# A change to a kernel

A Trainium2 kernel in Tile for eight cores. Each change is traced through the code before it is run; then its result is given, and at the end why.

## The inputs

From the reference program:

~~~python
kernel_name = 'mk_hybrid_d1_jaxref_r8_ef69be'
~~~

The reference program's inputs, by name, type and shape, before any split over the cores:

~~~text
L0_attn_a_hidden_states: bfloat16 [2, 1024, 256]
L0_attn_a_Wq: bfloat16 [256, 256]
L0_attn_a_bq: bfloat16 [256]
L0_attn_a_Wk: bfloat16 [256, 256]
L0_attn_a_bk: bfloat16 [256]
L0_attn_a_Wv: bfloat16 [256, 256]
L0_attn_a_bv: bfloat16 [256]
L0_attn_a_Wo: bfloat16 [256, 256]
L0_attn_a_bo: bfloat16 [256]
L0_attn_b_wq: bfloat16 [256, 256]
L0_attn_b_wk: bfloat16 [256, 64]
L0_attn_b_wv: bfloat16 [256, 64]
L0_attn_b_wo: bfloat16 [256, 256]
L0_ffn_w_gate: bfloat16 [256, 1024]
L0_ffn_w_up: bfloat16 [256, 1024]
L0_ffn_w_down: bfloat16 [1024, 256]
~~~

## The kernel

This version passes the check below.

~~~python
from contextlib import ExitStack, nullcontext
import ml_dtypes
import numpy as np
from concourse import bass, mybir
from concourse.libnrt import (
    PhysicalAddress,
    get_dma_mask_from_physical,
    logical_to_physical_core_id,
)
F32 = mybir.dt.float32
BF16 = mybir.dt.bfloat16
F16 = mybir.dt.float16
I32 = mybir.dt.int32
AF = mybir.ActivationFunctionType
OP = mybir.AluOpType
ENG = mybir.EngineType
P = 128
D = 256
H = 32
HD = 8
EPS = 1e-5
SCALE = 1.0 / float(np.sqrt(8.0))
GROUPS = [list(range(8))]
KVW = 208
def input_shard_spec():
    return {"L0_attn_a_hidden_states": ("core_a", None, None)}
def _peer(arm, rank):
    base = arm.logical - arm.logical % 8
    me = int(arm) % 128
    ph = logical_to_physical_core_id(base + rank, arm.node_id_4, trn_type="TRN2") % 128
    return PhysicalAddress.from_phys(ph), get_dma_mask_from_physical(me, ph)
def _split_engines(masks):
    n = 16 // len(masks)
    taken, out = 0, []
    for m in masks:
        free = [e for e in range(16) if (m & ~taken) >> e & 1][:n]
        assert len(free) == n
        s = sum(1 << e for e in free)
        taken |= s
        out.append(s)
    return out, n
def kernel(tc, ins, outs):
    nc = tc.nc
    V, A, G, T, S = nc.vector, nc.scalar, nc.gpsimd, nc.tensor, nc.sync
    x_in = ins["L0_attn_a_hidden_states"]
    out = outs[0]
    bf = ml_dtypes.bfloat16
    j = np.arange(P)[:, None]
    i = np.arange(P)[None, :]
    eye = np.eye(P, dtype=np.float32)
    negd0 = np.where(j < i, -1e10, 0.0).astype(np.float32)
    keep0 = (j >= i).astype(np.float32)
    keep1 = (j < i).astype(np.float32)
    c_tab = nc.inline_tensor(np.concatenate([eye, negd0, keep0, keep1], axis=1).astype(bf), name="ctab")
    c_eyeh = nc.inline_tensor(eye.astype(np.float16), name="eyeh")
    keepw = np.stack([keep1 if (k % 4) > 0 else np.ones_like(keep1) for k in range(8)]).astype(bf)
    c_keepw = nc.inline_tensor(keepw, name="keepw")
    blk = (np.arange(P)[:, None] // HD == np.arange(16)[None, :]).astype(bf)
    c_blk = nc.inline_tensor(blk, name="blk")
    jrow = np.tile(np.repeat(3 - np.arange(4), 64), 2).reshape(1, 512)
    c_j = nc.inline_tensor(np.ascontiguousarray(np.broadcast_to(jrow, (P, 512)).astype(np.int32)), name="jtab")
    with ExitStack() as es:
        cp = es.enter_context(tc.sbuf_pool(name="const", bufs=1))
        wp = es.enter_context(tc.sbuf_pool(name="work", bufs=2))
        pp = es.enter_context(tc.sbuf_pool(name="probs", bufs=4))
        ps_s = es.enter_context(tc.psum_pool(name="ps_s", bufs=2))
        ps_m = es.enter_context(tc.psum_pool(name="ps_m", bufs=2))
        ps_pv = es.enter_context(tc.psum_pool(name="ps_pv", bufs=2))
        pid = S.partition_id()
        xt = cp.tile([P, 8, D], BF16, name="xt")
        xrows = x_in[0]
        def load_x(s):
            base = ((pid + s) % 4) * 256
            S.dma_start(
                out=xt[:, 2 * s : 2 * s + 2, :],
                in_=xrows[bass.ds(base, 256), :].rearrange("(t p) f -> p t f", p=P),
            )
        def load_w(eng, name, cols):
            t = cp.tile([P, 2, cols], BF16, name="w_" + name)
            eng.dma_start(out=t[:], in_=ins[name].rearrange("(k p) c -> p k c", p=P))
            return t
        def load_col(eng, name):
            t = cp.tile([P, 2], BF16, name="c_" + name)
            with nc.allow_non_contiguous_dma(reason="bias columns"):
                eng.dma_start(out=t[:], in_=ins[name].rearrange("(k p) -> p k", p=P))
            return t
        def load_row(eng, name):
            t = cp.tile([P, D], BF16, name="r_" + name)
            eng.dma_start(out=t[:], in_=ins[name][:].partition_broadcast(P))
            return t
        blkm = cp.tile([P, 16], BF16, name="blkm")
        A.dma_start(out=blkm[:], in_=c_blk[:, :])
        wq = load_w(A, "L0_attn_a_Wq", D)
        load_x(0)
        identh_t = cp.tile([P, P], F16, name="identh")
        S.dma_start(out=identh_t[:], in_=c_eyeh[:, :])
        identh = identh_t[:]
        wk = load_w(S, "L0_attn_a_Wk", D)
        bqc = load_col(S, "L0_attn_a_bq")
        bkc = load_col(S, "L0_attn_a_bk")
        wv = load_w(S, "L0_attn_a_Wv", D)
        bvb = load_row(S, "L0_attn_a_bv")
        load_x(1)
        load_x(2)
        load_x(3)
        xh = cp.tile([64, 4, D], BF16, name="xh")
        S.dma_start(out=xh[:], in_=xrows[bass.ds((pid % 4) * 256, 256), :].rearrange("(a p) f -> p a f", p=64))
        bob = load_row(S, "L0_attn_a_bo")
        wg = load_w(S, "L0_ffn_w_gate", 1024)
        wu = load_w(S, "L0_ffn_w_up", 1024)
        wd = cp.tile([P, 2, 4, D], BF16, name="wd")
        S.dma_start(out=wd[:], in_=ins["L0_ffn_w_down"].rearrange("(g p j) c -> p g j c", g=2, p=P))
        jt = cp.tile([P, 512], I32, name="jt")
        S.dma_start(out=jt[:], in_=c_j[:, :])
        wqb0 = load_w(S, "L0_attn_b_wq", D)
        wkb0 = load_w(S, "L0_attn_b_wk", 64)
        wvb = load_w(S, "L0_attn_b_wv", 64)
        ct = cp.tile([P, 4, P], BF16, name="ct")
        S.dma_start(out=ct[:], in_=c_tab[:, :].rearrange("p (a f) -> p a f", a=4))
        ident, nd0, kp0, kp1 = (ct[:, a, :] for a in range(4))
        kpw_t = cp.tile([P, P], BF16, name="kpw_t")
        S.dma_start(out=kpw_t[:], in_=c_keepw[bass.ds(pid, 1), :, :].rearrange("o p f -> (o p) f"))
        woh = cp.tile([P, 2, D], BF16, name="woh")
        wobh = cp.tile([P, 2, D], BF16, name="wobh")
        woa_v = ins["L0_attn_a_Wo"].rearrange("(k i d) n -> i k d n", i=2, d=8)
        wob_v = ins["L0_attn_b_wo"].rearrange("(v c i d) n -> c i v d n", v=8, c=2, i=2)
        for i2 in range(2):
            for c2 in range(2):
                S.dma_start(out=woh[c2 * 64 : c2 * 64 + 64, i2, :], in_=woa_v[i2, c2 * 8 : c2 * 8 + 8])
                S.dma_start(out=wobh[c2 * 64 : c2 * 64 + 64, i2, :], in_=wob_v[c2, i2])
        mhalf = cp.tile([P, 1], F32, name="mhalf")
        G.memset(mhalf[:], -0.5)
        epst = cp.tile([P, 1], F32, name="epst")
        V.memset(epst[:], EPS)
        warm = cp.tile([P, 1], F32, name="warm")
        A.activation(warm[:], epst[:], AF.Sqrt)
        msk = cp.tile([P, 16, 64], BF16, name="msk")
        V.tensor_copy(msk[:], blkm[:].unsqueeze(2).to_broadcast([P, 16, 64]))
        def evac_T(src, n=P, dst=None, tag="xnT"):
            pst = ps_m.tile([P, 2, P], F16, name="ps_t", tag="m")
            for c in range(2):
                T.transpose(pst[:, c, :], src[:, c * P : (c + 1) * P], identh)
            if dst is None:
                dst = wp.tile([P, 2, n], F16, name="xT", tag=tag + str(n))[:]
            V.tensor_copy(dst, pst[:, :, 0:n])
            return dst
        xn_pad = [cp.tile([P, D], F16, name="xn_pad%d" % k) for k in range(3)]
        cT_pad = [cp.tile([P, 192], F16, name="cT_pad%d" % k) for k in range(2)]
        hb_pad = [cp.tile([P, 9 * 64], BF16, name="hb_pad%d" % k) for k in range(2)]
        turn = {"xn": 0, "cT": 0, "hb": 0}
        def padded(kind, tiles):
            turn[kind] += 1
            return tiles[turn[kind] % len(tiles)]
        def stats(xa, n):
            st = wp.tile([n, 6], F32, name="st", tag="st")
            V.bn_stats(st[:], xa)
            mv = wp.tile([n, 2], F32, name="mv", tag="mv")
            V.bn_aggr(mv[:], st[:])
            return mv
        def rstd_pool(mv, n):
            ve = wp.tile([n, 1], F32, name="ve", tag="ve")
            V.tensor_scalar(ve[:], mv[:, 1:2], EPS, None, OP.add)
            r = wp.tile([n, 1], F32, name="r", tag="r")
            G.tensor_tensor(r[:], ve[:], mhalf[0:n, :], OP.pow)
            return r
        def rstd_act(mv, n):
            sd = wp.tile([n, 1], F32, name="sd", tag="sd")
            A.activation(sd[:], mv[:, 1:2], AF.Sqrt, bias=epst[:])
            r = wp.tile([n, 1], F32, name="ra", tag="ra")
            V.reciprocal(r[:], sd[:])
            return r
        def normed(xa, mv, r, n):
            xn = wp.tile([P, D], F16, name="xn", tag="xn") if n == P else padded("xn", xn_pad)
            V.tensor_scalar(xn[0:n], xa, mv[:, 0:1], r[:], OP.subtract, OP.mult)
            return xn[:]
        KT = [cp.tile([P, 8, P], BF16, name="KT%d" % c) for c in range(2)]
        VA = cp.tile([P, 8, H, 9], BF16, name="VA")
        QB = [[cp.tile([P, 16, P], BF16, name="QB%d%d" % (h, c)) for c in range(2)] for h in range(2)]
        xbo = cp.tile([64, 4, D], F32, name="xbo")
        def expand_q(dst, q, tok):
            V.tensor_tensor(dst[:, :, tok], q[:, tok].unsqueeze(1).to_broadcast([P, 16, 64]), msk[:], OP.mult)
        HALF = (slice(0, 64), slice(64, P))
        def proj_q(t, xnT, c, eng):
            psq = ps_m.tile([P, P], F32, name="psq", tag="m")
            for kt in range(2):
                T.matmul(psq[:], wq[:, kt, c * P : (c + 1) * P], xnT[:, kt, :], start=kt == 0, stop=kt == 1)
            qs = wp.tile([P, P], BF16, name="qs", tag="qs")
            if eng is A:
                A.activation(qs[:], psq[:], AF.Identity, bias=bqf[:, c : c + 1])
            else:
                V.tensor_scalar(qs[:], psq[:], bqf[:, c : c + 1], None, OP.add)
            return qs
        def proj_k(t, xnT, cs):
            psk = ps_m.tile([P, 2, P], F32, name="psk", tag="m")
            for c in cs:
                for kt in range(2):
                    T.matmul(psk[:, c, :], wk[:, kt, c * P : (c + 1) * P], xnT[:, kt, :],
                             start=kt == 0, stop=kt == 1)
                V.tensor_scalar(KT[c][:, t, :], psk[:, c, :], bkf[:, c : c + 1], None, OP.add)
        def proj_v(t, xnT):
            psv = ps_m.tile([P, D], F32, name="psv", tag="m")
            for kt in range(2):
                T.matmul(psv[:], xnT[:, kt, :], wv[:, kt, :], start=kt == 0, stop=kt == 1)
            V.tensor_tensor(VA[:, t, :, 0:8], psv[:].rearrange("p (h d) -> p h d", d=8),
                            bvb[:].rearrange("p (h d) -> p h d", d=8), OP.add)
        bqf = cp.tile([P, 2], F32, name="bqf")
        bkf = cp.tile([P, 2], F32, name="bkf")
        def scores(u):
            sp = ps_s.tile([P, 1024], F32, name="sp", tag="s")
            neg = u["neg"]
            for b in range(2):
                q = u["q"](b)
                dst = sp[:, b * 512 : b * 512 + 512]
                if len(q.shape) == 3:
                    qdst = dst.rearrange("p (h t) -> p h t", h=q.shape[1])
                else:
                    qdst = dst.rearrange("p (v h t) -> p v h t", v=q.shape[1], h=q.shape[2])
                T.matmul(qdst, u["kt"], q, start=True, stop=neg is None)
                if neg is not None:
                    T.matmul(dst.rearrange("p (h t) -> p h t", t=64), ident,
                             neg.unsqueeze(1).to_broadcast([P, 8, 64]), start=False, stop=True)
            u["pr"] = pp.tile([P, 1024], BF16, name="pr", tag="p")
            A.activation(u["pr"][:], sp[:], AF.Exp, scale=SCALE)
            if u["keep"] is not None:
                pr3 = u["pr"][:].rearrange("p (h t) -> p h t", t=64)
                V.tensor_tensor(pr3, pr3, u["keep"].unsqueeze(1).to_broadcast([P, 16, 64]), OP.mult)
        def weigh(u):
            for k in range(8):
                T.matmul(u["out"](k), u["pr"][:, k * P : (k + 1) * P], u["v"](k),
                         start=u["first"] and k == 0, stop=u["last"], skip_group_check=True)
        pending = []
        chains = []
        def advance():
            room = 520
            for ch in list(chains):
                if ch not in chains:
                    continue
                for _ in range(2 if ch["urgent"] else 1):
                    if ch["cost"] is not None and ch["cost"] <= room:
                        room -= ch["cost"]
                        ch["cost"] = next(ch["gen"], None)
                if ch["cost"] is None:
                    chains.remove(ch)
        def finish(*names):
            for ch in list(chains) if names else chains[::-1]:
                if not names or ch["name"] in names:
                    for _ in ch["gen"]:
                        pass
                    chains.remove(ch)
        def push(u, lag=2):
            if u is not None:
                scores(u)
                pending.append(u)
            while len(pending) > (lag if u is not None else 0):
                w = pending.pop(0)
                weigh(w)
                if w["after"] is not None:
                    name, gen, urgent = w["after"]()
                    chains.append(dict(name=name, gen=gen, urgent=urgent, cost=0))
            if u is not None:
                advance()
            else:
                finish()
        def attn_out(parts, w, xres):
            rl = wp.tile([P, 16], F32, name="rlh", tag="rlh")
            cx = wp.tile([P, 16, 8], F16, name="cxh", tag="cxh")
            for sl, pv in parts:
                V.reciprocal(rl[sl, :], pv[:, :, 8])
            for sl, pv in parts:
                V.tensor_tensor(cx[sl], pv[:, :, 0:8], rl[sl, :].unsqueeze(2).to_broadcast([pv.shape[0], 16, 8]), OP.mult)
            yield 70
            pst = ps_m.tile([P, P], F16, name="ps_c", tag="m")
            T.transpose(pst[:], cx[:].rearrange("p h d -> p (h d)"), identh)
            cT = padded("cT", cT_pad)
            V.tensor_copy(cT[:, 0:P], pst[:])
            yield 260
            pso = ps_m.tile([P, D], F32, name="pso", tag="m")
            for i2 in range(2):
                T.matmul(pso[:], cT[:, i2 * 64 : i2 * 64 + P], w[:, i2, :], start=i2 == 0, stop=i2 == 1)
            x1 = wp.tile([64, D], F32, name="x1", tag="x1", bufs=4)
            V.tensor_tensor(x1[:], pso[0:64], xres, OP.add)
            return x1
        def ln_T(x1, dst=None):
            mv = stats(x1, 64)
            r = rstd_pool(mv, 64)
            xn = normed(x1, mv, r, 64)
            yield 0
            yield 0
            yield 130
            return evac_T(xn, 64, dst)
        wg4 = wg[:].rearrange("p k (g q j) -> p k g j q", g=2, j=4)
        wu4 = wu[:].rearrange("p k (g q j) -> p k g j q", g=2, j=4)
        def ffn(x1, dst, silu=False):
            hT = yield from ln_T(x1)
            pg = ps_m.tile([P, 2, 4, 64], F32, name="pg", tag="m")
            pu = ps_m.tile([P, 2, 4, 64], F32, name="pu", tag="m")
            fl = lambda t: t[:].rearrange("p g j q -> p (g j q)")
            new = lambda name, dt=F32: wp.tile([P, 2, 4, 64], dt, name=name, tag=name)
            ga = new("ga")
            for dst_ps, w4 in ((pg, wg4), (pu, wu4)):
                for g in range(2):
                    yield 260
                    for jj in range(4):
                        for kt in range(2):
                            T.matmul(dst_ps[:, g, jj, :], w4[:, kt, g, jj, :], hT[:, kt, :],
                                     start=kt == 0, stop=kt == 1)
                if dst_ps is pg:
                    if silu:
                        A.activation(fl(ga), fl(pg), AF.Silu)
                    else:
                        th = new("th")
                        A.activation(fl(th), fl(pg), AF.Tanh, scale=0.5)
                        V.scalar_tensor_tensor(fl(ga), fl(th), 1.0, fl(pg), OP.add, OP.mult)
            hh = new("hh")
            V.tensor_tensor(fl(hh), fl(ga), fl(pu), OP.mult)
            ke = new("ke", I32)
            V.scalar_tensor_tensor(fl(ke), fl(hh).bitcast(I32), 0x7FFFFFFC, jt[:], OP.bitwise_and, OP.bitwise_or)
            kf = ke[:].bitcast(F32)
            mx = wp.tile([P, 2, 2, 64], F32, name="mx", tag="mx")
            V.tensor_tensor(mx[:], kf[:, :, 0:2, :], kf[:, :, 2:4, :], OP.max)
            mn = wp.tile([P, 2, 2, 64], F32, name="mn", tag="mn")
            V.tensor_tensor(mn[:], kf[:, :, 0:2, :], kf[:, :, 2:4, :], OP.min)
            lo = wp.tile([P, 3, 2, 64], F32, name="lo", tag="lo")
            V.tensor_tensor(lo[:, 0], mx[:, :, 0, :], mx[:, :, 1, :], OP.min)
            V.tensor_tensor(lo[:, 1], mn[:, :, 0, :], mn[:, :, 1, :], OP.max)
            V.tensor_tensor(lo[:, 2], lo[:, 0], lo[:, 1], OP.max)
            mk = new("mk")
            V.tensor_tensor(mk[:], kf, lo[:, 2].unsqueeze(2).to_broadcast([P, 2, 4, 64]), OP.is_ge)
            hb = padded("hb", hb_pad)
            V.tensor_tensor(hb[:, 0:512], fl(hh), fl(mk), OP.mult)
            for _ in range(5):
                yield 0
            pd = ps_m.tile([P, D], F32, name="pd", tag="m")
            for m in range(8):
                if m % 2 == 0:
                    yield 260
                T.matmul(pd[:], hb[:, m * 64 : m * 64 + P], wd[:, m // 4, m % 4, :], start=m == 0, stop=m == 7)
            if silu:
                V.tensor_tensor(dst, pd[0:64], x1, OP.add)
            else:
                V.scalar_tensor_tensor(dst, pd[0:64], 0.5, x1, OP.mult, OP.add)
        mv0 = stats(xt[:, 0, :], P)
        r0 = rstd_act(mv0, P)
        xT0 = evac_T(normed(xt[:, 0, :], mv0, r0, P), P)
        mv1 = stats(xt[:, 1, :], P)
        r1 = rstd_act(mv1, P)
        V.tensor_copy(bqf[:], bqc[:])
        V.tensor_copy(bkf[:], bkc[:])
        for c in range(2):
            qs0 = proj_q(0, xT0, c, A)
            proj_k(0, xT0, (c,))
            expand_q(QB[0][c], qs0, HALF[0])
            expand_q(QB[0][c], qs0, HALF[1])
        V.memset(VA[:, 0, :, 8:9], 1.0)
        proj_v(0, xT0)
        V.memset(VA[:, 1:8, :, 8:9], 1.0)
        tile_T = {}
        def prep(t):
            mv, r = (mv1, r1) if t == 1 else (None, None)
            if mv is None:
                mv = stats(xt[:, t, :], P)
                r = rstd_pool(mv, P)
            xT = evac_T(normed(xt[:, t, :], mv, r, P), P, tag="xnT1" if t == 1 else "xnT")
            tile_T[t] = xT
            proj_k(t, xT, (0, 1))
            proj_v(t, xT)
        prep(1)
        wqb = cp.tile([P, 2, 2, P], BF16, name="wqb")
        wkb = cp.tile([P, 2, P], BF16, name="wkb")
        kv_own = [cp.tile([P, KVW], BF16, name="kv_own%d" % h) for h in range(2)]
        kv_in = [cp.tile([P, 3, KVW], BF16, name="kv_in%d" % h) for h in range(2)]
        x2 = cp.tile([64, 4, D], F32, name="x2")
        XT2 = [cp.tile([P, 2, P], F16, name="XT2_%d" % h) for h in range(2)]
        QB2 = [[cp.tile([P, 16, P], BF16, name="QC%d%d" % (h, c)) for c in range(2)] for h in range(2)]
        gath = [cp.tile([64, 8, D], BF16, name="gath%d" % k) for k in range(4)]
        def prep_rest():
            for k in range(4):
                G.tensor_tensor(xbo[:, k, :], xh[:, k, :], bob[0:64, :], OP.add)
            for kt in range(2):
                for t in range(2):
                    G.tensor_copy(
                        wqb[:, kt, t, :].rearrange("p (i v d) -> p i v d", i=2, d=8),
                        wqb0[:, kt, :].rearrange("p (v t i d) -> p t i v d", t=2, i=2, d=8)[:, t],
                    )
            for u in range(2):
                G.tensor_copy(wkb[:, :, u * 64 : u * 64 + 64], wkb0[:])
            for h in range(2):
                G.memset(kv_own[h][:], 1.0)
            for k in range(3):
                G.memset(xn_pad[k][64:P, :], 0.0)
            for k in range(2):
                G.memset(cT_pad[k][:, P:], 0.0)
                G.memset(hb_pad[k][:, 512:], 0.0)
            for gt in gath:
                G.memset(gt[:], 0.0)
        def exchange_kv(h):
            with tc.collective(replica_groups=GROUPS, shared_outs=[kv_in[h][:]], sems=1, alternate_barrier_sems=True) as cc:
                for arm in tc.SwitchCoreId([ENG.Pool], n=128):
                    me = arm.logical % 8
                    b, r = me // 4, me % 4
                    peers = [(s, _peer(arm, b * 4 + (r - s) % 4)) for s in (1, 2, 3)]
                    masks, n = _split_engines([m for _, (_, m) in peers])
                    cc.remote_dma_fused([
                        bass.RemoteDMATransfer(
                            dma_engine_mask=mk, srcs=[kv_own[h][:]],
                            dsts=[bass.Dst(kv_in[h][:, s - 1, :], rid=pa.rid, pnc=pa.pnc, write_sem=cc.sems[0].sem)],
                            alu_op=bass.HOSTGEN_ALU_COPY,
                        )
                        for (s, (pa, _)), mk in zip(peers, masks)
                    ])
                cc.wait_inc(cc.sems[0], 3 * n, acquire=[kv_in[h][:]])
        def send_out(h, src):
            with tc.collective(replica_groups=GROUPS, shared_outs=[gath[h][:]], sems=1, alternate_barrier_sems=True) as cc:
                for arm in tc.SwitchCoreId([ENG.Pool], n=128):
                    me = arm.logical % 8
                    pa, mask = _peer(arm, 0)
                    cc.remote_dma_fused([
                        bass.RemoteDMATransfer(
                            dma_engine_mask=mask, srcs=[src],
                            dsts=[bass.Dst(gath[h][:, me, :], rid=pa.rid, pnc=pa.pnc, write_sem=cc.sems[0].sem)],
                            alu_op=bass.HOSTGEN_ALU_COPY,
                        )
                    ])
                    if me == 0:
                        base = arm.logical - me
                        n = 0
                        for rr in range(8):
                            phs = logical_to_physical_core_id(base + rr, arm.node_id_4, trn_type="TRN2") % 128
                            n += bin(get_dma_mask_from_physical(phs, int(arm) % 128)).count("1")
                        cc.wait_inc(cc.sems[0], n, acquire=[gath[h][:]])
            ov = out[:, :, :].flatten().rearrange("(k p f) -> p k f", k=8, p=256)
            S.dma_start(out=ov[h * 64 : h * 64 + 64], in_=gath[h][:])
        def kv_b(h):
            xT = XT2[h]
            ps = ps_m.tile([P, 512], F32, name="pskv", tag="m")
            for kt in range(2):
                T.matmul(ps[:, 0:P], wkb[:, kt, :], xT[:, kt, :], start=kt == 0, stop=kt == 1)
            for kt in range(2):
                T.matmul(ps[:, P : P + 64], xT[:, kt, :], wvb[:, kt, :], start=kt == 0, stop=kt == 1)
            V.tensor_copy(kv_own[h][:, 0:P], ps[:, 0:P])
            V.tensor_copy(kv_own[h][:, P : P + 72].rearrange("p (v e) -> p v e", e=9)[:, :, 0:8],
                          ps[:, P : P + 64].rearrange("p (v d) -> p v d", d=8))
            exchange_kv(h)
        def q_b(k):
            h, tok = k // 2, HALF[k % 2]
            psq = ps_m.tile([P, 2, 64], F32, name="psq2", tag="m")
            for c in range(2):
                for kt in range(2):
                    T.matmul(psq[:, c, :], wqb[:, kt, c, :], XT2[h][:, kt, tok], start=kt == 0, stop=kt == 1)
            qs = wp.tile([P, 2, 64], BF16, name="qs2", tag="qs2")
            V.tensor_copy(qs[:], psq[:])
            for c in range(2):
                V.tensor_tensor(QB2[h][c][:, :, tok], qs[:, c, :].unsqueeze(1).to_broadcast([P, 16, 64]), msk[:], OP.mult)
        def units_a(k, t, pv):
            h, tok = k // 2, HALF[k % 2]
            for c in range(2):
                yield dict(
                    q=lambda b, c=c: QB[h][c][:, b * 8 : b * 8 + 8, tok],
                    kt=KT[c][:, t, :],
                    v=lambda j, c=c: VA[:, t, c * 16 + 2 * j : c * 16 + 2 * j + 2, :].rearrange("p h e -> p (h e)"),
                    out=lambda j, c=c: pv[:, c * 8 + j, :],
                    first=t == 0 and c == 0, last=t == 7, neg=None, keep=None,
                    after=(lambda: (("a", k), after_a(k, pv), k == 3)) if t == 7 and c == 1 else None,
                )
        def after_a(k, pv):
            h, tok = k // 2, HALF[k % 2]
            x1 = yield from attn_out([(HALF[0], pv[0:64, :, 0:9]), (HALF[1], pv[64:P, :, 9:18])], woh, xbo[:, k, :])
            yield from ffn(x1[:], x2[:, k, :])
            yield from ln_T(x2[:, k, :], XT2[h][:, :, tok])
            if k % 2 == 1:
                yield 200
                finish(("a", k - 1))
                kv_b(h)
            yield 130
            q_b(k)
        def new_pv():
            return ps_pv.tile([P, 16, 18], F32, name="pv", tag="pv")
        pva = [new_pv(), new_pv()]
        for t in range(4):
            prep(t + 2)
            for k in range(2):
                for u in units_a(k, t, pva[k]):
                    push(u)
        prep(6)
        prep(7)
        prep_rest()
        for k in range(2):
            if k == 1:
                for c in range(2):
                    qs1 = proj_q(1, tile_T[1], c, V)
                    expand_q(QB[1][c], qs1, HALF[0])
                    expand_q(QB[1][c], qs1, HALF[1])
            for t in range(4, 8):
                for u in units_a(k, t, pva[k]):
                    push(u)
        for k in range(2, 4):
            pv = new_pv()
            for t in range(8):
                for u in units_a(k, t, pv):
                    push(u)
        pvb = [ps_pv.tile([P, 2, 16, 9], F32, name="pvb%d" % h, tag="pv") for h in range(2)]
        def units_b(k, kh, slot, first, last):
            h, tok = k // 2, HALF[k % 2]
            src = kv_own[kh][:] if slot == 0 else kv_in[kh][:, slot - 1, :]
            va = src[:, P : P + 72].rearrange("p (v e) -> p v e", e=9)
            keep = None
            if slot == 0 and kh <= h:
                keep = (kp0 if kh == h else kp1)[:, tok]
            elif slot == 3 and h == 0 and kh == 1:
                keep = kpw_t[:, tok]
            neg = None
            if k == 0 and kh == 0 and slot == 0:
                neg, keep = nd0[:, tok], None
            for c in range(2):
                qv = QB2[h][c][:].rearrange("p (i v) t -> p v i t", i=2)
                yield dict(
                    q=lambda b, qv=qv: qv[:, b * 4 : b * 4 + 4, :, tok],
                    kt=src[:, 0:P], v=lambda j: va[:, j, :],
                    out=lambda j, c=c: pvb[h][:, k % 2, c * 8 + j, :],
                    first=first and c == 0, last=last, neg=neg, keep=keep,
                    after=(lambda: (("b", k), after_b(k), k == 2)) if last and c == 1 else None,
                )
        def after_b(k):
            x3 = yield from attn_out([(slice(0, P), pvb[k // 2][:, k % 2])], wobh, x2[:, k, :])
            ob = wp.tile([64, D], BF16, name="ob", tag="ob")
            yield from ffn(x3[:], ob[:], silu=k == 3)
            send_out(k, ob[:])
        started = set()
        for k, kh in ((0, 0), (1, 0), (2, 0), (0, 1), (1, 1), (2, 1), (3, 0), (3, 1)):
            for n, slot in enumerate((1, 2, 3, 0) if kh == 0 else (0, 1, 2, 3)):
                finish(("a", k), ("a", 0), ("a", 1))
                if kh == 1:
                    finish(("a", 2), ("a", 3))
                for u in units_b(k, kh, slot, k // 2 not in started, kh == 1 and n == 3):
                    push(u)
                started.add(k // 2)
        push(None)
~~~

## The check

Each version is built for the chip and then run in the instruction-level simulator with its race detector on. The run must end, and the outputs must be finite and agree with the reference within bounds. A version can fail by a data race, a semaphore race, a deadlock, NaN or inf, wrong values, a read of memory that it has not written, or a refusal by the build. The simulator fills memory that was never written with NaN and refuses most reads of bytes that still belong to an earlier tile. Tile gives a tile its slot at its first write; tiles of one tag take their slots in the order in which the code first writes them, while other ready work may be reordered; a deadlock over slots is found when the kernel is built.

## Change 1, to the kernel above

~~~diff
--- before.py
+++ after.py
@@ -231,16 +231,18 @@
         pending = []
         chains = []
         def advance():
-            room = 520
+            room = 420
             for ch in list(chains):
                 if ch not in chains:
                     continue
-                for _ in range(2 if ch["urgent"] else 1):
-                    if ch["cost"] is not None and ch["cost"] <= room:
-                        room -= ch["cost"]
-                        ch["cost"] = next(ch["gen"], None)
-                if ch["cost"] is None:
-                    chains.remove(ch)
+                ch["wait"] -= 1
+                if ch["wait"] <= 0 and (ch["cost"] <= room or ch["urgent"]):
+                    room -= ch["cost"]
+                    step = next(ch["gen"], None)
+                    if step is None:
+                        chains.remove(ch)
+                    else:
+                        ch["wait"], ch["cost"] = step
         def finish(*names):
             for ch in list(chains) if names else chains[::-1]:
                 if not names or ch["name"] in names:
@@ -256,7 +258,7 @@
                 weigh(w)
                 if w["after"] is not None:
                     name, gen, urgent = w["after"]()
-                    chains.append(dict(name=name, gen=gen, urgent=urgent, cost=0))
+                    chains.append(dict(name=name, gen=gen(urgent), urgent=urgent, cost=0, wait=0))
             if u is not None:
                 advance()
             else:
@@ -268,12 +270,12 @@
                 V.reciprocal(rl[sl, :], pv[:, :, 8])
             for sl, pv in parts:
                 V.tensor_tensor(cx[sl], pv[:, :, 0:8], rl[sl, :].unsqueeze(2).to_broadcast([pv.shape[0], 16, 8]), OP.mult)
-            yield 70
+            yield 2, 70
             pst = ps_m.tile([P, P], F16, name="ps_c", tag="m")
             T.transpose(pst[:], cx[:].rearrange("p h d -> p (h d)"), identh)
             cT = padded("cT", cT_pad)
             V.tensor_copy(cT[:, 0:P], pst[:])
-            yield 260
+            yield 1, 260
             pso = ps_m.tile([P, D], F32, name="pso", tag="m")
             for i2 in range(2):
                 T.matmul(pso[:], cT[:, i2 * 64 : i2 * 64 + P], w[:, i2, :], start=i2 == 0, stop=i2 == 1)
@@ -284,13 +286,11 @@
             mv = stats(x1, 64)
             r = rstd_pool(mv, 64)
             xn = normed(x1, mv, r, 64)
-            yield 0
-            yield 0
-            yield 130
+            yield 4, 130
             return evac_T(xn, 64, dst)
         wg4 = wg[:].rearrange("p k (g q j) -> p k g j q", g=2, j=4)
         wu4 = wu[:].rearrange("p k (g q j) -> p k g j q", g=2, j=4)
-        def ffn(x1, dst, silu=False):
+        def ffn(x1, dst, silu=False, urgent=False):
             hT = yield from ln_T(x1)
             pg = ps_m.tile([P, 2, 4, 64], F32, name="pg", tag="m")
             pu = ps_m.tile([P, 2, 4, 64], F32, name="pu", tag="m")
@@ -299,7 +299,8 @@
             ga = new("ga")
             for dst_ps, w4 in ((pg, wg4), (pu, wu4)):
                 for g in range(2):
-                    yield 260
+                    if not urgent or (dst_ps is pg and g == 0):
+                        yield 1, 260
                     for jj in range(4):
                         for kt in range(2):
                             T.matmul(dst_ps[:, g, jj, :], w4[:, kt, g, jj, :], hT[:, kt, :],
@@ -328,12 +329,11 @@
             V.tensor_tensor(mk[:], kf, lo[:, 2].unsqueeze(2).to_broadcast([P, 2, 4, 64]), OP.is_ge)
             hb = padded("hb", hb_pad)
             V.tensor_tensor(hb[:, 0:512], fl(hh), fl(mk), OP.mult)
-            for _ in range(5):
-                yield 0
+            yield 6, 0
             pd = ps_m.tile([P, D], F32, name="pd", tag="m")
             for m in range(8):
-                if m % 2 == 0:
-                    yield 260
+                if m % 2 == 0 and m > 0 and not urgent:
+                    yield 1, 260
                 T.matmul(pd[:], hb[:, m * 64 : m * 64 + P], wd[:, m // 4, m % 4, :], start=m == 0, stop=m == 7)
             if silu:
                 V.tensor_tensor(dst, pd[0:64], x1, OP.add)
@@ -460,18 +460,18 @@
                     v=lambda j, c=c: VA[:, t, c * 16 + 2 * j : c * 16 + 2 * j + 2, :].rearrange("p h e -> p (h e)"),
                     out=lambda j, c=c: pv[:, c * 8 + j, :],
                     first=t == 0 and c == 0, last=t == 7, neg=None, keep=None,
-                    after=(lambda: (("a", k), after_a(k, pv), k == 3)) if t == 7 and c == 1 else None,
+                    after=(lambda: (("a", k), lambda urgent: after_a(k, pv, urgent), k == 3)) if t == 7 and c == 1 else None,
                 )
-        def after_a(k, pv):
+        def after_a(k, pv, urgent):
             h, tok = k // 2, HALF[k % 2]
             x1 = yield from attn_out([(HALF[0], pv[0:64, :, 0:9]), (HALF[1], pv[64:P, :, 9:18])], woh, xbo[:, k, :])
-            yield from ffn(x1[:], x2[:, k, :])
+            yield from ffn(x1[:], x2[:, k, :], urgent=urgent)
             yield from ln_T(x2[:, k, :], XT2[h][:, :, tok])
             if k % 2 == 1:
-                yield 200
+                yield 1, 200
                 finish(("a", k - 1))
                 kv_b(h)
-            yield 130
+            yield 1, 130
             q_b(k)
         def new_pv():
             return ps_pv.tile([P, 16, 18], F32, name="pv", tag="pv")
@@ -484,6 +484,7 @@
         prep(6)
         prep(7)
         prep_rest()
+        es.enter_context(tc.manual_schedule(engines={ENG.PE, ENG.Activation}))
         for k in range(2):
             if k == 1:
                 for c in range(2):
@@ -518,12 +519,12 @@
                     kt=src[:, 0:P], v=lambda j: va[:, j, :],
                     out=lambda j, c=c: pvb[h][:, k % 2, c * 8 + j, :],
                     first=first and c == 0, last=last, neg=neg, keep=keep,
-                    after=(lambda: (("b", k), after_b(k), k == 2)) if last and c == 1 else None,
+                    after=(lambda: (("b", k), lambda urgent: after_b(k, urgent), k == 2)) if last and c == 1 else None,
                 )
-        def after_b(k):
+        def after_b(k, urgent):
             x3 = yield from attn_out([(slice(0, P), pvb[k // 2][:, k % 2])], wobh, x2[:, k, :])
             ob = wp.tile([64, D], BF16, name="ob", tag="ob")
-            yield from ffn(x3[:], ob[:], silu=k == 3)
+            yield from ffn(x3[:], ob[:], silu=k == 3, urgent=urgent)
             send_out(k, ob[:])
         started = set()
         for k, kh in ((0, 0), (1, 0), (2, 0), (0, 1), (1, 1), (2, 1), (3, 0), (3, 1)):
~~~

### Trace

**Step 1, the diff in order.**
- `advance()`: `room` goes from 520 to 420. Each chain now carries a `wait` counted in advances, takes at most one step per advance, and urgent chains step whatever the room.
- `push`: the generator is built as `gen(urgent)`, with `cost=0, wait=0`.
- `attn_out`, `ln_T`: yields become pairs (2,70), (1,260), (4,130). Tag "m" tiles `ps_c`, `pso`, `ps_t` are touched.
- `ffn`: takes a new `urgent` argument. pg/pu yields are (1,260) and are dropped, except the first, when urgent. The five zero yields plus the yield at m=0 become (6,0), and pd yields stay before m=2,4,6 unless urgent. Tag "m" tiles are `pg`, `pu`, `pd`.
- `units_a`, `after_a`, `units_b`, `after_b`: lambdas take `urgent`; k==3 (a) and k==2 (b) are urgent.
- `tc.manual_schedule(engines={ENG.PE, ENG.Activation})` is entered after `prep_rest()`.

**Step 2, plumbing.** Does every yield now unpack into two values? `ch["wait"], ch["cost"] = step` receives pairs from `attn_out`, `ln_T`, `ffn` and `after_a`, and no bare number is left. `finish` drains with `for _ in ch["gen"]`, which ignores values. `w["after"]()` returns (name, lambda, bool), and `gen(urgent)` gives the generator. This closes.

**Step 3, late binding.** Could `lambda urgent: after_a(k, pv, urgent)` see a later k? `k` and `pv` are parameters of `units_a`, so each call has its own, and `after_b(k, urgent)` is alike. Closed by `def units_a(k, t, pv)`.

**Step 4, what tag "m" holds.** `ps_m` has `bufs=2`; `pg` is 2·4·64·4 = 2048 bytes, one bank. With `ps_s` (2 × 4096 bytes, four banks) and `ps_pv` (two banks), all eight banks are taken, so exactly two "m" slots exist. A non-urgent chain can stop with a slot open at three places: pg between g=0 and g=1, pu between g=0 and g=1, and pd from m=0,1 until m=6,7. `ps_c`, `pso`, `ps_t` and `psq2` open and close inside one step.

Under manual scheduling, PE takes its instructions in the order in which the code writes them. The question is whether two chains stand open while a third tile is first written. Its PE instruction would then precede the matmuls that close the other two. Before the change, PE work of an open tile could be moved ahead of a stalled transpose.

**Step 5, one chain alone.** Counting from its first advance as 1: start 1, `ps_c` 3, `pso` 4, `ps_t` 8, pg 9 and 10, pu 11 and 12, pd 18 to 21. An a-chain goes on with `ps_t` 25, then `q_b` 26 (even k) or `kv_b` 26 and `q_b` 27 (odd k). A unit pushed at n is weighed at n+2 because `lag=2`.

**Step 6, the a-chains.** Call the first push of k=1, t=4 number 1.
- a0 starts at 2, a1 at 10, a2 at 26, a3 at 42.
- a0: pg 10, 11; pu 12, 13; pd 19 to 22 (the first pd step costs 0).
- a1: `ps_c` 12 (70 fits in 420−260=160), `pso` blocked at 13 and done at 14, `ps_t` 18, pg g=0 at 19. From 20 to 22 a0 spends 260, so 260 > 160 blocks a1; pg g=1 follows at 23.
- During 19 to 22 both slots are open, but a2 starts only at 26 and no third tile is written.
- a1 pu 24, 25, pd 31 to 34. a2 `ps_c` 28, `ps_t` 33, pg 35, 36, pu 37, 38. a1 `ps_t` 38, `kv_b(0)` 39, `q_b(1)` 40. Each has one other slot to use.
- a3 is urgent: `ps_c` 44 and `pso` 45 beside a2's pd (44 to 47), which is two slots. Its pg and pu run whole at 50, pd whole at 56, and `kv_b(1)` at 61.

The a-phase is free of the cycle.

**Step 7, data readiness of b.** Units b start at push 41, after `q_b(0)` at 27 and `q_b(1)` at 40, and the `finish` calls force a2 and a3 where needed. kh==1 starts at 65, after a3 ends near 62. `kv_in` is covered by `acquire=[kv_in[h][:]]`. No gap shows.

**Step 8, the b-chains.** Eight pushes per (k, kh) pair: (0,1) is 65–72, (1,1) 73–80, (2,1) 81–88, (3,0) 89–96. So b0 starts at 74, b1 at 82, b2 (urgent) at 90.
- b0: `ps_c` 76, `pso` 77, `ps_t` 81, pg 82, 83, pu 84, 85, then (6,0) leads to 91.
- b1: `ps_c` 84, `pso` blocked at 85 and done at 86, `ps_t` 90.
- Push 90: b1 takes 130, room 290; b2 starts, yields (2,70).
- Push 91: b0 runs pd m=0,1 at cost 0 and opens one slot. b1 has 260 ≤ 420, runs pg g=0 and opens the other. b2's wait falls to 1.
- Push 92: b0 spends 260 on m=2,3, with pd still open. b1 finds 260 > 160 and pg stays open. b2's wait reaches 0 and 70 ≤ 160, so it writes `T.transpose(pst[:], cx[:]...)` into a new "m" tile `ps_c`.

Both slots are held. pd is freed only after m=6,7 (push 94) and the V read; pg only after g=1 (push 95) and the Tanh and `scalar_tensor_tensor` reads. All those matmuls stand behind the transpose on PE. The `finish` calls of these pushes name only "a" chains, so nothing drains b0 or b1 before it.

**Step 9, other places.** Activation order: `pg`'s Tanh is issued after pg g=1, so it cannot free pg early. The final `finish()` runs later and is not reached. `padded("hb", ...)` reuse is tracked by tile dependencies and causes no earlier failure.

**Step 10, forecast.** The transpose at push 92 waits for an "m" slot that only later PE matmuls can free, with PE held to code order. This rests on `manual_schedule` keeping that order, which its `engines` argument indicates. No earlier fault was found. The build should report a deadlock over slots.

Verdict before the run: it deadlocks (chance of passing: 8 in 100).

### Result

The version deadlocked.

~~~text
concourse.bass_interp.DeadlockException: Deadlock detected!
Tile ps_c_2846 (needed by I-2847, InstMatmult from kernel.py::275) is waiting for a slot of tag 'm' of pool 'ps_m' (bufs=2); all of that tag's slots are held by pd_2820, pg_2800.
If the tiles on a line above must be live at the same time, raise bufs= for their tag or give some of them another tag.
Core 0, ins I-2848, InstTensorCopy from kernel.py::277 deadlocked waiting for instruction I-2847, InstMatmult from kernel.py::275 to complete in instruction I-2848
Core 0, ins I-2850, InstMatmult from kernel.py::218 deadlocked waiting for instruction I-2847, InstMatmult from kernel.py::275 to start in instruction I-2850
Core 0, ins I-2851, InstMatmult from kernel.py::218 deadlocked waiting for instruction I-2850, InstMatmult from kernel.py::218 to start in instruction I-2851
Core 0, ins I-2853, InstActivation from kernel.py::223 deadlocked waiting for instruction I-2851, InstMatmult from kernel.py::218 to complete in instruction I-2853
Core 0, ins I-2853, InstActivation from kernel.py::223 deadlocked waiting for instruction I-2850, InstMatmult from kernel.py::218 to complete in instruction I-2853
Core 0, ins I-2854, InstMatmult from kernel.py::229 deadlocked waiting for instruction I-2851, InstMatmult from kernel.py::218 to start in instruction I-2854
Core 0, ins I-2855, InstMatmult from kernel.py::229 deadlocked waiting for instruction I-2854, InstMatmult from kernel.py::229 to start in instruction I-2855
Core 0, ins I-2856, InstMatmult from kernel.py::229 deadlocked waiting for instruction I-2854, InstMatmult from kernel.py::229 to start in instruction I-2856
Core 0, ins I-2857, InstMatmult from kernel.py::229 deadlocked waiting for instruction I-2854, InstMatmult fro
~~~

## Trying a fix

Step 8 found this: `ps_c_2846`, written by I-2847, is b2's transpose; `pd_2820` is b0's, `pg_2800` b1's. A repair must let only one chain pause with an "m" tile open. `hb_pad` needs a third tile, since `finish()` then runs b3 and b2 before b1's `pd`.

~~~diff
--- before.py
+++ after.py
@@ -147,5 +147,5 @@
         xn_pad = [cp.tile([P, D], F16, name="xn_pad%d" % k) for k in range(3)]
         cT_pad = [cp.tile([P, 192], F16, name="cT_pad%d" % k) for k in range(2)]
-        hb_pad = [cp.tile([P, 9 * 64], BF16, name="hb_pad%d" % k) for k in range(2)]
+        hb_pad = [cp.tile([P, 9 * 64], BF16, name="hb_pad%d" % k) for k in range(3)]
         turn = {"xn": 0, "cT": 0, "hb": 0}
         def padded(kind, tiles):
@@ -231,4 +231,10 @@
         pending = []
         chains = []
+        held = []
+        def hold():
+            if not held:
+                held.append(1)
+                yield 1, 260
+                held.pop()
         def advance():
             room = 420
@@ -300,6 +306,8 @@
             for dst_ps, w4 in ((pg, wg4), (pu, wu4)):
                 for g in range(2):
-                    if not urgent or (dst_ps is pg and g == 0):
+                    if g == 0 and (dst_ps is pg or not urgent):
                         yield 1, 260
+                    elif g == 1 and not urgent:
+                        yield from hold()
                     for jj in range(4):
                         for kt in range(2):
@@ -334,5 +342,5 @@
             for m in range(8):
                 if m % 2 == 0 and m > 0 and not urgent:
-                    yield 1, 260
+                    yield from hold()
                 T.matmul(pd[:], hb[:, m * 64 : m * 64 + P], wd[:, m // 4, m % 4, :], start=m == 0, stop=m == 7)
             if silu:
@@ -391,5 +399,6 @@
             for k in range(2):
                 G.memset(cT_pad[k][:, P:], 0.0)
-                G.memset(hb_pad[k][:, 512:], 0.0)
+            for t in hb_pad:
+                G.memset(t[:, 512:], 0.0)
             for gt in gath:
                 G.memset(gt[:], 0.0)
~~~

At push 91 b0 holds `pd`, so b1 runs `pg` whole and b2's transpose has a slot. b1 then ends `pu` at push 96, with its `hb` still unread when the final `finish()` writes those of b3 and b2; three tiles keep them apart, at 1152 more bytes per partition. `xnT64` and `ga` never need a third slot in this recount. A different hidden order on PE or Activation remains the main risk. Chance of passing: 84 in 100.

The patched version passed the check.

The run reports no build deadlock or race in the patched version, which was not run on a chip. It cures the fault. "must let only one chain pause" is too strong: step 6 shows two open tiles are safe when no third is written. Given up: a chain that finds `held` taken writes its tile whole for one charge, past `room`. Keeping `pd` whole was another place for the repair, not run. The third `hb_pad` tile was not tested alone. The try misplaces the end of the run. Counted on, `b2` writes its `hb` at push 98 and ends at push 104, and `b1` runs `pd` m=0 to 5 at pushes 102 to 104. So the final `finish()` runs only `b3` before `b1`'s last two `pd` matmuls. With two `hb_pad` tiles `b1` and `b3` would share one, and `b3` would overwrite it in code order before those two matmuls read it; the third tile prevents that.

## Why change 1 failed

Under `tc.manual_schedule(engines={ENG.PE, ENG.Activation})` PE keeps code order, so a tile's first write must not stand ahead of the matmuls that close the tiles holding every slot of its tag. Pausing with a tile open was possible before. In the first kernel the same two slots served without `manual_schedule`; ready PE work could pass the stalled transpose (likely the protection, not run separately).

On a chip. The build stops while the instructions are being ordered, so no program exists and nothing reaches a chip.

The trace in hindsight. The forecast was right, and step 8 decided it. Its recount holds, and the printed ids agree: from pd_2820, two pd matmuls, eight `pg` matmuls, one unit's scores and weigh (13 ids) and two more pd matmuls lead to 2846.

Step 10 rested on the name `manual_schedule` and its `engines` argument for code order on PE. The message settles that with I-2850 waiting for I-2847 to start. It also bears out step 6: the first stuck tile is b2's `ps_c`, after the a-phase. The patched version keeps `manual_schedule` and passes, so code order can stand once the pauses are limited.

To carry over. When a change pins PE to code order and lets generators yield with a PSUM tile half written, count the open tiles of each tag across all interleaved chains, push by push, and check that no new tile's first write comes before the matmuls that close the tiles holding every slot.
